# Cross-attention with rotary embedding, output projection and a 4-bit quantized dense layer

A Trainium2 kernel in raw Bass, and a series of changes to it. Each change is traced through the code, then its result is given.

The kernel programs five engines directly, and only named counting semaphores order one engine against another. Each fp32 operand is split in two: the scalar engine copies the high part, the vector or pool engine subtracts it to get the low part, and `products` sums three matmuls of these parts in PSUM. An opening phase builds keys and values in the banks of `BK_KV` and the first four query tiles in banks 2 and 3. Sixteen `attention` groups of eight units then overlap scores, softmax and the next query tiles, with weights passing through the two slots of `w_raw` and `wq_t`, counted by `raw_in`, `w_hi` and `w_lo`. The tail forms the output projection from seven block products over 16 pairs, and a dense layer with unpacked 4-bit weights, whose row tiles the sync engine stores as `ffn_added` counts them.

## The inputs

The reference program's inputs, by name, type and shape:

~~~text
x: float32 [8, 256, 1024]
ctx_4096: float32 [8, 256, 1024]
pos_BxS2: int32 [8, 256]
mask_BxSxS2_ik0: int32 [8, 256, 256]
L0_xattn_Wq: float32 [1024, 4096]
L0_xattn_Wk: float32 [1024, 1024]
L0_xattn_Wv: float32 [1024, 1024]
L0_xattn_Wo: float32 [4096, 1024]
L0_ffn_qweight: int32 [128, 1024]
L0_ffn_qzeros: int32 [8, 128]
L0_ffn_scales: float32 [8, 1024]
L0_ffn_bias: float32 [1024]
~~~

## The kernel

This version passes the check below. Parts that the changes do not touch are left out, as marked.

~~~python
from contextlib import ExitStack
import numpy as np
import concourse.bass as bass
from concourse import mybir
ALU = mybir.AluOpType
ACT = mybir.ActivationFunctionType
F32 = mybir.dt.float32
F32R = mybir.dt.float32r
I32 = mybir.dt.int32
U8 = mybir.dt.uint8
AX = mybir.AxisListType
P = 128
E = 1024
KT = E // P
B, S = 8, 256
H, KVH, D = 32, 8, 128
HD2 = D // 2
HALVES = 2
HB = B // HALVES
HT = HB * S
TT = HT // P
CT = 512
NW = 512
PAIRS = H // 2
UPG = 8
UNITS_B = HALVES * HB * PAIRS
TAIL = UNITS_B - HB
MAX_POS, THETA = 1024, 10000.0
SCALE = float(np.float32(1.0) / np.sqrt(np.float32(D)))
MASKED = -1e30
EPS = 1e-5
BITS = 4
NIB = 32 // BITS
GS = 128
L_M1, L_M7, L_M5, L_M2, L_M6, A11, A22 = range(7)
M1, M7, M4, M5, M3, M2, M6 = range(7)
BK_S, BK_Q, BK_T, BK_O = (0, 4), 2, 4, 6
BK_KV = (6, 7, 0, 1)
UNITS_A = 64
V_H0_N0, K_H0, V_H0_N1, V_H1_N1, K_H1, V_H1_N0 = 0, 8, 24, 32, 40, 56
TILES = ((0, 0), (1, 0), (0, 1), (1, 1))
C_H0, C_WV1, C_H1, C_WV0 = 0, 8, 12, 20
def rope_table():
    steps = np.arange(0, D, 2, dtype=np.float32) / np.float32(D)
    inv_freq = np.float32(1) / np.power(THETA, steps.astype(np.float64)).astype(np.float32)
    freqs = np.arange(MAX_POS, dtype=np.float32)[:, None] * inv_freq[None]
    cos = np.cos(freqs.astype(np.float64)).astype(np.float32)
    sin = np.sin(freqs.astype(np.float64)).astype(np.float32)
    return np.concatenate([cos, cos, sin, -sin], axis=1)
def build(nc, x, ctx_t, x_tiles, x_pieces, pos, mask, wq, wk, wv, wo, qweight, qzeros, scales, bias, table, ident, out):
    x_rows = x.rearrange("b s e -> (b s) e").rearrange("(r p) e -> r p e", p=P)
    o_rows = out.rearrange("b s e -> (b s) e").rearrange("(r p) e -> r p e", p=P)
    mask_rows = mask.rearrange("(h b) (q p) k -> h p b q k", p=P, b=HB)
    with ExitStack() as stack:
        def sem(name):
            return stack.enter_context(nc.semaphore(name))
        def dram(name, shape):
            return nc.dram_tensor(name, shape, F32, kind="Internal").ap()
        def sb(name, shape, dt):
            return stack.enter_context(nc.sbuf_tensor(name, shape, dt))
# ... lines 61 to 72 left out
        ps = stack.enter_context(nc.psum_tensor("ps", [P, 8, NW], F32))
        with ExitStack() as early:
            def sb_ab(name, shape, dt):
                return early.enter_context(nc.sbuf_tensor(name, shape, dt))
# ... lines 77 to 89 left out
        with ExitStack() as late:
            def sb_c(name, shape, dt):
                return late.enter_context(nc.sbuf_tensor(name, shape, dt))
# ... lines 93 to 187 left out
        def products(eng, dst, left, right, ks, first, last):
            for k in ks:
                lh, ll = left(k)
                rh, rl = right(k)
                eng.matmul(dst, lh, rh, start=(k == first), stop=False)
                eng.matmul(dst, lh, rl, start=False, stop=False)
                mm = eng.matmul(dst, ll, rh, start=False, stop=(k == last))
            return mm
# ... lines 196 to 201 left out
        def stores_before(k):
            return (k // 4) * 16
        def row_tile(r):
            tset, half, bb, qt = r // 8, r // 4 % 2, r // 2 % 2, r % 2
            return (half * HB + bb * 2 + tset) * 2 + qt
        M_LEFT = (L_M1, L_M7, A22, L_M5, A11, L_M2, L_M6)
        RIGHT_SUMS = {M1: ALU.add, M7: ALU.add, M4: ALU.subtract, M3: ALU.subtract, M6: ALU.add}
        EVEN, ODD = 0, 8
        M_TO = {M1: ((ODD, 1, ALU.add),),
# ... lines 211 to 213 left out
                M3: ((EVEN, 1, ALU.add), (ODD, 1, ALU.add)),
                M2: ((ODD, 0, ALU.add), (ODD, 1, ALU.subtract)),
                M6: ((ODD, 1, ALU.add),)}
        def spared(m):
            return len(M_TO[m]) == 2, sum(len(M_TO[i]) == 2 for i in range(m))
        def rights_in(s):
            n = s // 2 + 1
            return (n + min(n, PAIRS // 2)) * 16
        def sums_before(s):
            m, p = s // PAIRS, s % PAIRS
            return sum(PAIRS for i in range(m) if i in RIGHT_SUMS) + (p if m in RIGHT_SUMS else 0)
        STEPS = 7 * PAIRS
        DENSE_AT = (25, 28, 34, 37, 40, 43, 54, 57)
        @block.sync
        def _(sp):
            sp.dma_start(identity[:, :], ident).then_inc(ident_in, 16)
            def load_ring(item):
                if item >= 2:
                    sp.wait_ge(c_lo, item - 1)
                if C_WV1 <= item < C_H1:
                    sp.dma_start(cring_wv[item % 2], wv[1, item - C_WV1]).then_inc(c_in[item % 2], 16)
                elif item >= C_WV0:
                    sp.dma_start(cring_wv[item % 2], wv[0, item - C_WV0]).then_inc(c_in[item % 2], 16)
                else:
                    t = item if item < TT else item - C_H1 + TT
                    sp.dma_start(cring[item % 2], ctx_t[t]).then_inc(c_in[item % 2], 16)
            def load_head(i, src):
                if i >= 2:
                    sp.wait_ge(w_lo, i - 1)
                sp.dma_start(w_raw[i % 2], src).then_inc(raw_in[i % 2], 16)
            def load_rows(t):
                if t >= 2:
                    sp.wait_ge(ln_chain, 2 * t - 2)
                sp.dma_start(xring[t % 2][:, :], x_rows[t]).then_inc(x_in[t % 2], 16)
            def load_piece(i):
                if i < 2:
                    sp.wait_ge(ln_chain, 4 * TT)
                elif i >= 4:
                    sp.wait_ge(xc_stored[i % 4], 16)
                sp.dma_start(x_pair[i % 4], x_pieces[i]).then_inc(x_in[i % 4], 16)
            def store_piece(i):
                sp.wait_ge(x_centred, i + 1)
                sp.dma_start(xc_dram[i], x_pair[i % 4]).then_inc(xc_stored[i % 4], 16)
            def load_tile(t):
                if t < 4:
                    sp.wait_ge(xc_stored[t], 32)
                else:
                    sp.wait_ge(x_lo, t - 3)
                sp.dma_start(x_tile[t % 4], x_tiles[t]).then_inc(x_in[t % 4], 16)
            load_ring(0)
            for a in range(4):
                sp.dma_start(wv_raw[a], wv[0, a]).then_inc(wv_in[a], 16)
            load_ring(1)
            sp.dma_start(idx[:, :], pos).then_inc(pos_in, 16)
            for t in range(2, 5):
                load_ring(t)
            for i in range(2):
                sp.wait_ge(wv_lo, i + 1)
                load_head(i, wk[i])
                load_ring(5 + i)
            sp.dma_start(mask_i, mask_rows[0]).then_inc(mask_in, 16)
            load_ring(7)
# ... lines 276 to 374 left out
            def attention(G, half, first=False, last=False, switch=False):
                g, nh = (0, 1) if switch else (G - half * 8 + 1, half)
                for u8 in range(UPG):
                    par, b = u8 // 4, u8 % 4
                    p = (G - half * 8) * 2 + par
                    tail = last and par == 1
                    if first and 2 <= u8 <= 5:
                        load_next(u8 - 2)
                    if switch and u8 in (3, 4, 5):
                        load_next((4, 5, 7)[u8 - 3])
                    if last and u8 == 1:
                        load_step(0)
                        load_step(1)
                    if b < 2 and not (last and par == 0) and not last:
                        src = wq[(2 * (p + 2) + b) % H] if switch else wq[G * 4 + (2 * par + 4 + b - 32 * half)]
                        sp.wait_ge(w_lo, G * 4 + (2 * par + b + 19))
                        sp.dma_start(w_raw[b], src).then_inc(raw_in[b], 16)
                    if not last and par == 1:
                        sp.wait_ge(s_done, G * 16 + (2 * u8 + 2))
                        load_k(g, b, nh)
                    if u8 < 3 and not first:
                        sp.wait_ge(av_done, G * UPG + (u8 - 2))
                        hold(sp)
                        load_v(G - half * 8, u8 + 1, half)
                    if u8 == 7 and not last:
                        sp.wait_ge(av_done, G * UPG + 5)
                        hold(sp)
                        load_v(g, 0, nh)
                    if not tail:
                        store_squares(G, u8)
                    if switch and u8 == 4:
                        load_next(6)
                    if switch and u8 in (3, 5):
                        c = (u8 - 3) // 2
                        sp.wait_ge(q_rot, 62 + 2 * c)
                        sp.dma_start(rope[:, c, :, :], rope_dram[1, c]).then_inc(rope_in[c], 16)
                    qq = (u8 - 4) // 2
                    if not (first and qq < 0):
                        if u8 % 2 == 0:
                            store_outputs(G * 4 + qq, G * 2 + qq // 2, qq % 2)
                        else:
                            store_sums(G * 4 + qq, G * 2 + qq // 2, qq % 2)
                    if not tail:
                        load_turned(G, u8, first=first and u8 < 2)
                if last:
                    load_step(2)
                    load_step(3)
            def load_step(s):
                m, p = s // PAIRS, s % PAIRS
                if s < 2:
                    sp.wait_ge(x_lo, TT)
                    sp.wait_ge(w_lo, 80)
                    for i in range(2):
                        sp.wait_ge(o_stored[i], (17 + s) * 32)
# ... lines 429 to 437 left out
                if m == M1:
                    sp.dma_start(raw[:, 0:NW], wo[p, 0, :, 0:NW]).then_inc(right_in[s % 2], 16)
                    sp.dma_start(raw[:, NW:E], wo[p, 1, :, NW:E]).then_inc(right_in[s % 2], 16)
                elif m in (M7, M6):
                    sp.dma_start(raw[:, :], wo[p, 1 if m == M7 else 0]).then_inc(right_in[s % 2], 16)
                elif m == M4:
                    sp.dma_start(blocks, wo[p, :, :, 0:NW].rearrange("j d c -> d j c")).then_inc(right_in[s % 2], 16)
                elif m == M3:
                    sp.dma_start(blocks, wo[p, :, :, NW:E].rearrange("j d c -> d j c")).then_inc(right_in[s % 2], 16)
                elif m == M5:
                    sp.dma_start(raw[:, 0:NW], wo[p, 1, :, NW:E]).then_inc(right_in[s % 2], 16)
                else:
                    sp.dma_start(raw[:, 0:NW], wo[p, 0, :, 0:NW]).then_inc(right_in[s % 2], 16)
            attention(0, 0, first=True)
            with sp.Fori(1, 7) as G:
# ... lines 453 to 457 left out
            for s in range(4, STEPS):
# ... lines 459 to 465 left out
                if s < 20:
                    r = (s - 4 + 8) % 16
                    sp.dma_start(rows[:, r, :], x_rows[row_tile(r)]).then_inc(rows_in[r // 8], 16)
                if s == 20:
                    sp.dma_start(packed, qweight).then_inc(dense_in, 16)
                if s == 21:
                    sp.dma_start(scale_rows, scales.rearrange("r (a n) -> r a n", a=1).broadcast_to([KT, P // KT, E])
                                 ).then_inc(dense_in, 16)
                if s == 22:
                    sp.dma_start(zero_words[:, :],
                                 qzeros.rearrange("g (a w) -> g a w", a=1).broadcast_to([KT, P // KT, E // NIB])
                                 ).then_inc(dense_in, 16)
                if s == 23:
                    sp.dma_start(bias_rows[:, :], bias.rearrange("(a n) -> a n", a=1).broadcast_to([P, E])
                                 ).then_inc(bias_in, 16)
            for r in range(16):
                if r < 15:
                    sp.wait_ge(ffn_added, 2 * r + 2)
                    sp.dma_start(o_rows[row_tile(r)], rows[:, r, :]).then_inc(out_stored, 16)
                else:
                    for n in range(2):
                        sp.wait_ge(ffn_added, 2 * r + n + 1)
                        sp.dma_start(o_rows[row_tile(r)][:, n * NW:(n + 1) * NW], rows[:, r, n * NW:(n + 1) * NW]
                                     ).then_inc(out_stored, 16)
            sp.wait_ge(out_stored, 17 * 16)
        @block.tensor
        def _(pe):
            pe.wait_ge(ident_in, 16)
            def kv_bank(k):
                if k >= 4:
                    if is_value(k - 4):
                        pe.wait_ge(kv_lo, k - 3)
                    else:
                        pe.wait_ge(k_rot, keys_before(k - 4) + 1)
                return ps[:, BK_KV[k % 4], :]
            def value_unit(k, items=None, first=False):
                t = k % TT
# ... lines 503 to 511 left out
            def key_unit(k, head):
                c = k % 2
                if c == 0:
                    pe.wait_ge(w_lo, head + 1)
                products(pe, kv_bank(k), lambda i: [wq_t[:, head % 2, i, l, :] for l in range(2)],
                         lambda i: [act_v[:, l, i, c * CT:(c + 1) * CT] for l in range(2)],
# ... lines 518 to 550 left out
            def query(pair, i, part, m, pieces=None):
                j, c = i % 2, i // 2
                if part == 0:
                    if i < 2:
                        pe.wait_ge(w_lo, pair * 2 + (17 + j))
                    pe.wait_ge(q_rot, m - 1)
                for k0 in (4 * part, 4 * part + 2):
                    if pieces is not None:
                        pe.wait_ge(next_lo, pieces + k0 // 2 + 1)
                    mm = products(pe, ps[:, BK_Q + j, :], lambda k: [wq_t[:, j, k, l, :] for l in range(2)],
                                  lambda k: [act_v[:, l, k, c * CT:(c + 1) * CT] for l in range(2)],
                                  range(k0, k0 + 2), 0, KT - 1)
                if part == 1:
                    mm.then_inc(q_done, 1)
            def score(G, u8, first=False, fresh=False):
                par, b = u8 // 4, u8 % 4
                c = b // 2
                if first:
                    pe.wait_ge(q_lo, 2)
                elif b % 2 == 0:
                    pe.wait_ge(q_lo, G * UPG + (4 * par + 2 * c + 2))
                if par == 0:
                    pe.wait_ge(k_in[b], G * 16 + 16)
                if not fresh:
                    pe.wait_ge(max_done, G * 16 + (2 * u8 - 2))
                for j in range(2):
                    for qt in range(2):
                        q0 = b % 2 * S + qt * P
                        mm = products(pe, ps[:, BK_S[u8 % 2] + j, qt * S:(qt + 1) * S],
                                      lambda k: [q_parts[:, c, j, l, q0:q0 + P] for l in range(2)],
                                      lambda k: [k_parts[:, b, l, :] for l in range(2)], [0], 0, 0)
                    mm.then_inc(s_done, 1)
            def weigh(G, u8, fresh=False, tail=False):
                par, b = u8 // 4, u8 % 4
                if par == 0:
# ... lines 586 to 609 left out
            def attention(G, first=False, switch=False, last=False):
                for u8 in range(UPG):
                    i, pair = u8 % 4, G * 2 + (u8 // 4 + 1)
                    if u8 < UPG - 1:
                        score(G, u8 + 1, fresh=first and u8 == 0)
                    elif not last:
                        score(G + 1, 0)
                    if last and u8 >= 4:
                        if u8 < 6:
                            weigh(G, u8 - 2)
                        if u8 > 4:
                            weigh(G, u8 - 1, tail=True)
                        turn(u8)
                        continue
                    pieces = 2 * (u8 - 4) if switch and u8 in (4, 6) else None
                    query(pair, i, 0, G * UPG + (u8 + 4), pieces)
                    if u8 >= 2:
                        weigh(G, u8 - 2, fresh=first and u8 < 4)
                    elif not first:
                        weigh(G - 1, UPG + u8 - 2)
                    query(pair, i, 1, G * UPG + (u8 + 4), pieces)
            pe.wait_ge(x_lo, TT // 2)
            for m, (j, c) in enumerate(TILES):
                if m == 2:
                    pe.wait_ge(x_lo, TT)
                if c == 0:
                    pe.wait_ge(w_lo, 17 + j)
                if m >= 2:
                    pe.wait_ge(q_rot, m - 1)
                if m == 3:
                    pe.wait_ge(kv_lo, UNITS_A)
                    score(0, 0, first=True, fresh=True)
                products(pe, ps[:, BK_Q + m % 2, :], lambda k: [wq_t[:, j, k, l, :] for l in range(2)],
                         lambda k: [act_v[:, l, k, c * CT:(c + 1) * CT] for l in range(2)],
                         range(KT), 0, KT - 1).then_inc(q_done, 1)
            attention(0, first=True)
            with pe.Fori(1, 7) as G:
                attention(G)
            attention(7, switch=True)
            with pe.Fori(8, 15) as G:
                attention(G)
            attention(15, last=True)
            def block_step(m, p, s, slot):
                pe.wait_ge(left_lo, s + 1)
                pe.wait_ge(right_lo, s + 1)
                ends = isinstance(p, int) and p == PAIRS - 1
                begins = isinstance(p, int) and p == 0
                onto = m == M7
# ... lines 658 to 694 left out
            def dense(r):
                pe.wait_ge(y_lo, 2 * r + 2)
                for n in range(2):
# ... lines 698 to 700 left out
                    else:
                        pe.wait_ge(ffn_added, 2 * (r - 2) + n + 1)
                    products(pe, ps[:, bank, :], lambda k: [x2t[r % 2][:, l, k, :] for l in range(2)],
                             lambda k: [w_parts[:, k, l, n * NW:(n + 1) * NW] for l in range(2)],
# ... lines 705 to 714 left out
        def _(act):
# ... lines 716 to 726 left out
            def head_hi(i, count, freed=None):
                act.wait_ge(raw_in[i % 2], count)
                if freed is not None:
                    act.wait_ge(*freed)
                act.activation(wq_t[:, i % 2, :, 0, :], w_raw[i % 2], ACT.Copy).then_inc(w_hi, 1)
# ... lines 732 to 815 left out
            def query_hi(tile, m, scored=None):
                j, c = tile
                act.wait_ge(q_sum, m + 1)
                if scored is not None:
                    act.wait_ge(s_done, scored)
                act.activation(q_parts[:, c, j, 0, :], rope_tmp[:, 0, :], ACT.Copy).then_inc(q_hi, 1)
# ... lines 822 to 830 left out
            def scaled(G, u8):
                par = u8 % 2
                act.wait_ge(inv_ready, G * UPG + (u8 + 1))
                for j in range(2):
                    for qt in range(2):
                        e = act.activation(probs[:, par, j, qt, :], probs[:, par, j, qt, :], ACT.Copy,
                                           scale=inv_sum[:, par, j, qt:qt + 1])
                e.then_inc(p_ready, 1)
# ... lines 839 to 851 left out
            def step_hi(s):
                if s < 2:
                    act.wait_ge(q_done, 128)
                else:
                    act.wait_ge(step_done, s - 1)
# ... lines 857 to 860 left out
                else:
                    act.wait_ge(right_in[s % 2], rights_in(s))
                act.activation(b_parts[:, s % 2, 0, :], wraw[s % 2][:, 0:NW], ACT.Copy).then_inc(right_hi, 1)
            def attention(G, first=False, last=False, switch=False):
                for u8 in range(UPG):
                    b = u8 % 4
                    tail = last and u8 >= 4
                    if b == 0 and not tail:
                        head_hi(1, G * 32 + (u8 // 4 * 16 + 10 * 16), (q_done, G * UPG + (u8 + 4)))
                    if b == 3 and not last:
                        head_hi(0, G * 32 + (u8 // 4 * 16 + 11 * 16), (q_done, G * UPG + (u8 + 4)))
                    if switch and 2 <= u8 <= 6:
                        for i in ((0, 1), (2,), (3,), (4, 5), (6, 7))[u8 - 2]:
                            split_next(i)
                    if not (last and u8 >= 5):
                        i = (u8 + 3) % 4
                        scored = G * 16 + (2 * (u8 + 1 - i) + (0 if i < 2 else 4))
                        query_hi(TILES[i], G * UPG + (u8 + 3), None if first and u8 == 0 else scored)
                    if u8 < UPG - 1:
                        nxt, nG = u8 + 1, G
                    else:
                        nxt, nG = 0, G + 1
                    if not (last and u8 == UPG - 1):
                        if last and u8 > 4:
                            act.wait_ge(tail_turned, u8 - 4)
                        elif not (first and u8 == 0):
                            act.wait_ge(squared, G * UPG + u8)
                        exponents(nG, nxt)
                    if last and u8 <= 4 or not last:
                        if u8 > 0:
                            turned_hi(G, u8 - 1, first=first and u8 < 3)
                        elif not first:
                            turned_hi(G - 1, UPG - 1)
                    if tail:
                        tail_high(u8)
                    if last and u8 in (5, 6):
                        step_hi(u8 - 5)
                    if not (last and u8 == UPG - 1):
                        scaled(nG, nxt)
            act.wait_ge(ident_in, 16)
            act.activation(row_sum[:, 0, 0, 0:1], identity[:, 0:1], ACT.Exp)
            query_hi(TILES[0], 0)
            query_hi(TILES[1], 1)
            head_hi(0, 10 * 16, (q_done, 3))
            query_hi(TILES[2], 2)
            exponents(0, 0)
            scaled(0, 0)
            act.wait_ge(rope_stored, 32)
            attention(0, first=True)
            with act.Fori(1, 7) as G:
                attention(G)
            attention(7, switch=True)
            with act.Fori(8, 15) as G:
                attention(G)
            attention(15, last=True)
            def dense_hi(i):
                if i == 0:
                    for s in range(2):
                        act.wait_ge(o_stored[s], 32 * 32)
                    act.wait_ge(sums_stored, 64 * 16)
                act.wait_ge(wf_full, i + 1)
                act.activation(w_parts[:, i, 0, :], w_full, ACT.Copy).then_inc(wf_hi, 1)
# ... lines 923 to 925 left out
                for i in range(8):
                    if i < 7:
                        act.wait_ge(m_done, 7 * m + i + 1)
                    else:
                        act.wait_ge(step_done, (m + 1) * PAIRS)
                    act.activation(spare[:, i, :], ps[:, i, :], ACT.Copy).then_inc(m_spared, 1)
            for s in range(2, STEPS):
                step_hi(s)
                if s % PAIRS == 0:
                    two, n = spared(s // PAIRS - 1)
                    if two:
                        product_copied(s // PAIRS - 1, n)
                if s - 1 in DENSE_AT:
                    dense_hi(DENSE_AT.index(s - 1))
                if s == 92:
                    act.wait_ge(ln_var, 2)
                    act.activation(ln_tmp[:, 1, 0:8], ln_tmp[:, 0, 0:8], ACT.Sqrt).then_inc(ln_root, 1)
            def dense_fill_hi(f):
                r, k = f // 2, 4 * (f % 2)
                act.wait_ge(y_done, f + 1)
                if r < 2:
                    act.wait_ge(step_done, STEPS - 1 + r)
                else:
                    act.wait_ge(ffn_done, 2 * (r - 1))
                act.activation(x2t[r % 2][:, 0, k:k + 4, :], ps[:, f % 2, :].rearrange("p (k t) -> p k t", k=4),
                               ACT.Copy).then_inc(y_hi, 1)
# ... lines 952 to 957 left out
        def _(dve):
            chain = [0]
            def ring_lo(item):
# ... lines 961 to 965 left out
                else:
                    t = item % TT if item < TT else item - C_H1
                    dst, hi, src = (act_v[:, 1, :, t * P:(t + 1) * P], act_v[:, 0, :, t * P:(t + 1) * P],
                                    cring[item % 2])
                dve.tensor_tensor(dst, src, hi.bitcast(F32), ALU.subtract).then_inc(c_lo, 1)
            def head_lo(i):
                dve.wait_ge(w_hi, i + 1)
                dve.tensor_tensor(wq_t[:, i % 2, :, 1, :], w_raw[i % 2], wq_t[:, i % 2, :, 0, :].bitcast(F32),
                                  ALU.subtract).then_inc(w_lo, 1)
            def value_lo(k):
                dve.wait_ge(kv_hi, k + 1)
                dve.tensor_tensor(kv_out[k % 4][:, 1, :], ps[:, BK_KV[k % 4], :], kv_out[k % 4][:, 0, :].bitcast(F32),
                                  ALU.subtract).then_inc(kv_lo, 1)
            def rotate(tmp, bank, c, done):
                dve.tensor_tensor(tmp[:, 0, :], ps[:, bank, :], rope[:, c, 0, :], ALU.mult)
# ... lines 981 to 990 left out
            def key_rot(k):
                dve.wait_ge(kv_done, k + 1)
                dve.wait_ge(kv_lo, k - 1)
                rotate(rope_half[k % 2], BK_KV[k % 4], k % 2, k_rot)
            def key_lo(k):
                dve.wait_ge(kv_hi, k + 1)
                dve.scalar_tensor_tensor(kv_out[k % 4][:, 1, :], rope_half[k % 2][:, 0, :], SCALE,
                                         kv_out[k % 4][:, 0, :].bitcast(F32), ALU.mult, ALU.subtract).then_inc(kv_lo, 1)
            def tile_stats(t, src):
                for n in range(2):
# ... lines 1001 to 1101 left out
            def query_rot(bank, c, m, first=False):
                dve.wait_ge(q_done, m + 1)
                if not first:
                    dve.wait_ge(q_lo, m)
                rotate(rope_tmp, BK_Q + bank, c, q_rot)
# ... lines 1107 to 1122 left out
            def inverse_sum(G, u8):
                par = u8 % 2
                dve.wait_ge(exp_done, G * 16 + (2 * u8 + 2))
                dve.reciprocal(inv_sum[:, par, :, :], row_sum[:, par, :, :]).then_inc(inv_ready, 1)
# ... lines 1127 to 1136 left out
            def out_copy(G, u8, fresh=False):
# ... lines 1138 to 1142 left out
                dve.tensor_copy(o_buf[:, slot, par, :, :].rearrange("p j (q a i) -> p (j q) a i", q=2, a=4),
                                ps[:, BK_O + par, :].rearrange("p (a n i) -> p n a i", a=4, n=4)).then_inc(o_copied, 1)
            def next_head_lo(j, count):
                dve.wait_ge(w_hi, count)
                dve.tensor_tensor(wq_t[:, j, :, 1, :], w_raw[j], wq_t[:, j, :, 0, :].bitcast(F32),
                                  ALU.subtract).then_inc(w_lo, 1)
            def tail_low(u8):
                for kt in range(2):
# ... lines 1151 to 1155 left out
            def attention(G, half, first=False, switch=False, fresh_masks=False, last=False):
                for u8 in range(UPG):
                    b = u8 % 4
                    tail = last and u8 >= 4
                    if not (last and u8 >= 5):
                        if switch and u8 in (5, 7):
                            dve.wait_ge(rope_in[(u8 - 5) // 2], 32)
                        query_rot((u8 + 3) % 2, TILES[(u8 + 3) % 4][1], G * UPG + (u8 + 3))
                    if not tail:
                        transpose_squares(G, u8)
                    if switch and u8 == 6:
                        rest_of_next(6)
                    if switch and u8 == 7:
                        set_mask(0, 1)
                    if u8 < UPG - 1:
                        nxt, nG, nh = u8 + 1, G, half
                    else:
                        nxt, nG, nh = 0, G + 1, 1 if switch else half
                    if not (last and u8 == UPG - 1):
                        masked(nG, nxt, nh, fresh=first and u8 == 0 or last and nxt >= 6)
                    if switch and u8 in (2, 4, 5, 6):
                        rest_of_next((0, None, 3, 4, 7)[u8 - 2])
                    if b == 0 and not tail:
                        next_head_lo(1, G * 4 + (2 * (u8 // 4) + 20))
                    if b == 3 and not last:
                        next_head_lo(0, G * 4 + (2 * (u8 // 4) + 21))
                    if tail:
                        if u8 < 6:
                            out_copy(G, u8 - 2)
                        if u8 > 4:
                            out_copy(G, u8 - 1)
                    elif u8 >= 2:
                        out_copy(G, u8 - 2, fresh=first and u8 < 6)
                    elif not first:
                        out_copy(G - 1, UPG + u8 - 2)
                    if not (last and u8 == UPG - 1):
                        inverse_sum(nG, nxt)
                    if switch and u8 in (2, 3, 5):
                        rest_of_next((1, 2, None, 5)[u8 - 2])
                    if switch and u8 == 7:
                        set_mask(1, 1)
                    if fresh_masks and u8 < 2:
                        set_mask(2 + u8, 1)
                    if last and u8 in (6, 7):
                        step_lo(u8 - 6)
                    if tail:
                        tail_low(u8)
            dve.wait_ge(x_centred, 8)
            for b in range(HB):
                set_mask(b, 0)
            for c in range(2):
                dve.wait_ge(rope_in[c], 16)
            for m in range(3):
                query_rot(m % 2, TILES[m][1], m, first=(m == 0))
            masked(0, 0, 0, fresh=True)
            next_head_lo(0, 19)
            inverse_sum(0, 0)
            attention(0, 0, first=True)
            with dve.Fori(1, 7) as G:
                attention(G, 0)
            attention(7, 0, switch=True)
            attention(8, 1, fresh_masks=True)
            with dve.Fori(9, 15) as G:
                attention(G, 1)
            attention(15, 1, last=True)
            out_copy(15, UPG - 1)
            def product_out(m):
                two, before = spared(m)
                for i in range(8):
# ... lines 1225 to 1234 left out
                    else:
                        dve.tensor_tensor(dst, dst, ps[:, i, :], ALU.subtract).then_inc(m_out, 1)
            def product_again(m, i):
                base, n, op = M_TO[m][1]
                dst = rows[:, base + i, n * NW:(n + 1) * NW]
                dve.tensor_tensor(dst, dst, spare[:, i, :], op).then_inc(m_added, 1)
            def dense_full(i):
                if i > 0:
                    dve.wait_ge(wf_lo, i)
                dve.tensor_scalar(w_full.bitcast(I32), packed, BITS * i, 2 ** BITS - 1, ALU.logical_shift_right,
                                  ALU.bitwise_and).then_inc(dq_step, 1)
                dve.wait_ge(dq_step, 2 * i + 1)
                dve.tensor_tensor(w_full, w_full.bitcast(I32), zeros_f, ALU.subtract).then_inc(dq_step, 1)
                dve.wait_ge(dq_step, 2 * i + 2)
                dve.tensor_tensor(w_full, w_full, scale_rows, ALU.mult).then_inc(wf_full, 1)
            def dense_lo(i):
                dve.wait_ge(wf_hi, i + 1)
                dve.tensor_tensor(w_parts[:, i, 1, :], w_full, w_parts[:, i, 0, :].bitcast(F32),
                                  ALU.subtract).then_inc(wf_lo, 1)
            def y_normalize(r):
                if r >= 4:
                    dve.wait_ge(y_done, 2 * (r - 4) + 2)
                dve.tensor_scalar(xn[r % 4].rearrange("p (j r) -> p j r", j=NIB),
                                  rows[:, r, :].rearrange("p (r j) -> p j r", j=NIB),
                                  mean_var[:, r, 0:1], inv_std[:, r:r + 1], ALU.subtract, ALU.mult).then_inc(y_norm, 1)
            def row_stats(r):
                tile_stats(r, rows[:, r, :])
            for s in range(2, STEPS):
# ... lines 1263 to 1270 left out
                if s > PAIRS and 2 <= s % PAIRS < 6:
                    if spared(s // PAIRS - 1)[0]:
                        for i in range(2):
                            product_again(s // PAIRS - 1, 2 * (s % PAIRS - 2) + i)
                if s == 24:
                    dve.wait_ge(dense_in, 48)
                    for i in range(NIB):
                        dve.tensor_scalar(zeros_f.rearrange("p (w i) -> p w i", i=NIB)[:, :, i], zero_words[:, :],
                                          BITS * i, 2 ** BITS - 1, ALU.logical_shift_right,
                                          ALU.bitwise_and).then_inc(z_step, 1)
                if s == 25:
                    dve.wait_ge(z_step, NIB)
                if s in DENSE_AT:
                    dense_full(DENSE_AT.index(s))
                if s - 1 in DENSE_AT:
                    dense_lo(DENSE_AT.index(s - 1))
                if 82 <= s < 90:
                    row_stats(s - 82)
                if s == 92:
                    inverse_std(1, 0, 8)
                if 94 <= s < 98:
                    y_normalize(s - 94)
            product_out(M6)
            def dense_fill_lo(f):
                r, k = f // 2, 4 * (f % 2)
                dve.wait_ge(y_hi, f + 1)
                dve.tensor_tensor(x2t[r % 2][:, 1, k:k + 4, :], ps[:, f % 2, :].rearrange("p (k t) -> p k t", k=4),
                                  x2t[r % 2][:, 0, k:k + 4, :].bitcast(F32), ALU.subtract).then_inc(y_lo, 1)
            for f in range(4):
                dense_fill_lo(f)
            for r in range(16):
# ... lines 1302 to 1306 left out
                for n in range(2):
# ... lines 1308 to 1310 left out
                    dst = rows[:, r, n * NW:(n + 1) * NW]
                    dve.tensor_tensor(dst, ps[:, 2 + 2 * (r % 2) + n, :], dst, ALU.add).then_inc(ffn_added, 1)
                if r + 2 < 16:
                    dense_fill_lo(2 * (r + 2))
# ... lines 1315 to 1318 left out
        def _(pool):
# ... lines 1320 to 1324 left out
            def rope_sum(tmp, wait, value, done):
                pool.wait_ge(wait, value)
                pool.tensor_tensor(tmp[:, 0, :], tmp[:, 0, :], tmp[:, 1, :], ALU.add).then_inc(done, 1)
# ... lines 1328 to 1339 left out
            def centre_piece(i):
                pool.wait_ge(x_in[i % 4], (8 if i % 4 < 2 else 0) * 16 + (i // 4 + 1) * 16)
                c = i // 4
                mean = moments[1][:, 0, c * CT:(c + 1) * CT].rearrange("p (a t) -> p a t", a=1).broadcast_to([P, 2, CT])
                pool.tensor_tensor(x_pair[i % 4], x_pair[i % 4], mean, ALU.subtract).then_inc(x_centred, 1)
            def centre_tile(t):
                pool.wait_ge(x_in[t % 4], (10 if t % 4 < 2 else 2) * 16 + (t // 4 + 1) * 16)
                mean = moments[0][:, 0, t * P:(t + 1) * P].rearrange("p (a t) -> p a t", a=1).broadcast_to([P, KT, P])
                pool.tensor_tensor(x_tile[t % 4], x_tile[t % 4], mean, ALU.subtract).then_inc(x_centred, 1)
            pool.wait_ge(idx_ready, 1)
            gather(0)
# ... lines 1351 to 1357 left out
                rope_sum(rope_half[u % 2], k_rot, 16 + u + 1, k_sum)
                if 2 <= u < 10:
                    centre_piece(u - 2)
                elif 11 <= u < 15:
                    centre_tile(u - 11)
            for t in range(4, TT):
                centre_tile(t)
            def query_lo(tile, m):
                j, c = tile
                pool.wait_ge(q_hi, m + 1)
                pool.tensor_tensor(q_parts[:, c, j, 1, :], rope_tmp[:, 0, :], q_parts[:, c, j, 0, :].bitcast(F32),
                                   ALU.subtract).then_inc(q_lo, 1)
            def turned_lo(G, u8):
                pool.wait_ge(pt_hi, G * UPG + (u8 + 1))
                hi, lo = [probs_t[u8 % 2][:, l, :, :, :].rearrange("p a k n -> p (a k n)") for l in range(2)]
                pool.tensor_tensor(lo, pt_raw[:, u8 % 2, :], hi.bitcast(F32), ALU.subtract).then_inc(pt_lo, 1)
            def combine(q, slot, part, fresh=False):
                a11, a12, a21, a22 = [o_buf[:, slot, a, j, :] for a in range(2) for j in range(2)]
                if part == 0:
                    pool.wait_ge(o_copied, q * 2 + 2)
                    if not fresh:
                        pool.wait_ge(sums_stored, q * 16)
                    pool.tensor_tensor(s_sums[:, L_M1, :], a11, a22, ALU.add)
                    pool.tensor_tensor(s_sums[:, L_M7, :], a12, a22, ALU.subtract)
                else:
                    pool.tensor_tensor(s_sums[:, L_M5, :], a11, a12, ALU.add)
                    pool.tensor_tensor(s_sums[:, L_M2, :], a21, a22, ALU.add)
                    pool.tensor_tensor(s_sums[:, L_M6, :], a21, a11, ALU.subtract).then_inc(comb_done, 1)
            def step_lo(s):
                pool.wait_ge(right_hi, s + 1)
                pool.tensor_tensor(b_parts[:, s % 2, 1, :], wraw[s % 2][:, 0:NW], b_parts[:, s % 2, 0, :].bitcast(F32),
                                  ALU.subtract).then_inc(right_lo, 1)
            def right_summed(s):
                m = s // PAIRS
# ... lines 1392 to 1395 left out
                if m == M4:
                    one, two = two, one
                pool.tensor_tensor(wraw[s % 2][:, 0:NW], one, two, RIGHT_SUMS[m]).then_inc(right_sum, 1)
            def attention(G, first=False, last=False):
                for u8 in range(UPG):
                    if not (last and u8 >= 6):
                        if u8 >= 2:
                            turned_lo(G, u8 - 2)
                        elif not first:
                            turned_lo(G - 1, UPG + u8 - 2)
                    if not (last and u8 >= 5):
                        rope_sum(rope_tmp, q_rot, G * UPG + (u8 + 4), q_sum)
                    qq = (u8 - 4) // 2
                    if not (first and qq < 0):
                        combine(G * 4 + qq, qq % 2, u8 % 2, fresh=first and qq == 0)
                    if not (last and u8 >= 5):
                        query_lo(TILES[(u8 + 3) % 4], G * UPG + (u8 + 3))
                    if last and u8 in (2, 3):
                        right_summed(u8 - 2)
                    if last and u8 in (6, 7):
                        step_lo(u8 - 6)
            for m in range(3):
                rope_sum(rope_tmp, q_rot, m + 1, q_sum)
                query_lo(TILES[m], m)
            attention(0, first=True)
            with pool.Fori(1, 7) as G:
                attention(G)
            attention(7)
            with pool.Fori(8, 15) as G:
                attention(G)
            attention(15, last=True)
            right_summed(2)
            for s in range(2, STEPS):
                step_lo(s)
                if s + 1 < STEPS:
                    right_summed(s + 1)
                if s in (3, 4, 6, 7):
# ... lines 1433 to 1435 left out
            for r in range(16):
                pool.wait_ge(y_norm, r + 1)
                pool.tensor_tensor(rows[:, r, :], rows[:, r, :], bias_rows[:, :], ALU.add).then_inc(biased, 1)
_INS = ["x", "ctx_4096", "x_tiles", "x_pieces", "pos_BxS2", "mask_BxSxS2_ik0", "L0_xattn_Wq", "L0_xattn_Wk", "L0_xattn_Wv",
        "L0_xattn_Wo", "L0_ffn_qweight", "L0_ffn_qzeros", "L0_ffn_scales", "L0_ffn_bias"]
# ... lines 1441 to 1453 left out
def kernel(**inputs):
# ... lines 1455 to 1460 left out
    args = [nc.dram_tensor(name, a.shape, mybir.dt.from_np(a.dtype), kind="ExternalInput").ap()
            for name, a in arrays.items()]
    out = nc.dram_tensor("out", (B, S, E), F32, kind="ExternalOutput").ap()
# ... lines 1464 to 1467 left out
~~~

## The check

Each version is built for the chip and then run in the instruction-level simulator with its race detector on. The run must end, and the outputs must be finite and agree with the reference within bounds. A version can fail by a data race (a PSUM bank conflict among them), a semaphore race, a deadlock, NaN or inf, wrong values, a read of memory that it has not written, or a refusal by the build. The simulator fills memory that was never written with NaN and refuses most reads of bytes that still belong to an earlier tile.

## Change 1, to the kernel above

~~~diff
--- before.py
+++ after.py
@@ -636,12 +636,11 @@
                     pe.wait_ge(w_lo, 17 + j)
                 if m >= 2:
                     pe.wait_ge(q_rot, m - 1)
-                if m == 3:
-                    pe.wait_ge(kv_lo, UNITS_A)
-                    score(0, 0, first=True, fresh=True)
                 products(pe, ps[:, BK_Q + m % 2, :], lambda k: [wq_t[:, j, k, l, :] for l in range(2)],
                          lambda k: [act_v[:, l, k, c * CT:(c + 1) * CT] for l in range(2)],
                          range(KT), 0, KT - 1).then_inc(q_done, 1)
+            pe.wait_ge(kv_lo, UNITS_A)
+            score(0, 0, first=True, fresh=True)
             attention(0, first=True)
             with pe.Fori(1, 7) as G:
                 attention(G)
~~~

The change moves the tensor engine's wait on `kv_lo` and the first `score(0, 0)` from before the fourth opening query product to after it. Two things are to be checked: whether the fourth product's bank `BK_Q + 1` and its operands `wq_t` and `act_v` are ready without the `kv_lo` wait, and whether no engine must see `s_done` from that score before `q_rot` can reach 2.

`BK_Q` is 2, so the product at `m == 3` writes bank 3. `BK_KV = (6, 7, 0, 1)` does not contain it, and its earlier product, `m == 1`, is covered by `pe.wait_ge(q_rot, m - 1)` at 2. `TILES[3]` is `(1, 1)`: head slot 1 was awaited at `m == 1` as `w_lo` 18, and `act_v` at `m == 2` as `x_lo` 8. Slot 1 is next overwritten by `head_hi(1, ...)`, which waits for `q_done` 4, this product's own increment. None of this rests on `kv_lo`. That wait still precedes the score, whose banks 0 and 1 are the ones shared with `BK_KV`.

`q_rot` reaches 2 in `query_rot` for tile 1, which waits for `q_done` 2 and `q_lo` 1. That `q_lo` needs pool's first `rope_sum`, then `query_hi(TILES[0], 0)`, then pool's first `query_lo`. The opening `query_hi` calls pass no `scored`, so they skip `s_done`. The scalar engine issues them ahead of `exponents(0, 0)`, and the vector engine issues three `query_rot` calls ahead of `masked(0, 0, 0, fresh=True)`. The fourth product therefore needs no score.

Verdict: it passes the check.

Result: the version passed the check.

## Change 2, to the kernel above

~~~diff
--- before.py
+++ after.py
@@ -479,15 +479,9 @@
                     sp.dma_start(bias_rows[:, :], bias.rearrange("(a n) -> a n", a=1).broadcast_to([P, E])
                                  ).then_inc(bias_in, 16)
             for r in range(16):
-                if r < 15:
-                    sp.wait_ge(ffn_added, 2 * r + 2)
-                    sp.dma_start(o_rows[row_tile(r)], rows[:, r, :]).then_inc(out_stored, 16)
-                else:
-                    for n in range(2):
-                        sp.wait_ge(ffn_added, 2 * r + n + 1)
-                        sp.dma_start(o_rows[row_tile(r)][:, n * NW:(n + 1) * NW], rows[:, r, n * NW:(n + 1) * NW]
-                                     ).then_inc(out_stored, 16)
-            sp.wait_ge(out_stored, 17 * 16)
+                sp.wait_ge(ffn_added, 2 * r + 2)
+                sp.dma_start(o_rows[row_tile(r)], rows[:, r, :]).then_inc(out_stored, 16)
+            sp.wait_ge(out_stored, 16 * 16)
         @block.tensor
         def _(pe):
             pe.wait_ge(ident_in, 16)
@@ -566,7 +560,7 @@
                 par, b = u8 // 4, u8 % 4
                 c = b // 2
                 if first:
-                    pe.wait_ge(q_lo, 2)
+                    pe.wait_ge(q_lo, 3)
                 elif b % 2 == 0:
                     pe.wait_ge(q_lo, G * UPG + (4 * par + 2 * c + 2))
                 if par == 0:
~~~

The change stores the last output row tile in one transfer instead of two, and makes the first `score` wait for `q_lo` at 3 instead of 2. Two things are to be checked: whether `q_lo` reaches 3 without anything issued after that wait on the tensor engine, and whether `ffn_added` at `2 * r + 2` covers both halves of row tile 15 with `out_stored` ending at exactly `16 * 16`.

The first score stands in `if m == 3:`, behind three issued products, so `q_done` reaches 3 without it. `query_rot` for tile 2 waits for `q_done` 3 and `q_lo` 2, and pool's third `rope_sum` follows. The scalar engine passes `head_hi(0, 10 * 16, (q_done, 3))` before `query_hi(TILES[2], 2)`. Its tenth load into `w_raw[0]` is head 18, for which `load_head` asks `w_lo` 17, and the tensor engine already passed 18 at `m == 1`. `exponents(0, 0)` and `masked(0, 0, 0, fresh=True)` come after these calls. Pool's third `query_lo` then makes `q_lo` 3, with nothing behind the new wait.

The vector engine finishes each row tile in two halves of 512 columns, each adding 1 to `ffn_added`. At `r` = 15, `2 * r + 2` is 32, the total of 16 × 2, so both halves are final. Sixteen transfers add 16 each to `out_stored`, which is 256. The Trainium skill's page "DMA: Bandwidth & Descriptors" says only the full 16 means a transfer has landed, and 256 needs all sixteen.

Verdict: it passes the check.

Result: the version passed the check.

## Change 3, on top of change 2

~~~diff
--- before.py
+++ after.py
@@ -38,6 +38,7 @@
 BK_KV = (6, 7, 0, 1)
 UNITS_A = 64
 V_H0_N0, K_H0, V_H0_N1, V_H1_N1, K_H1, V_H1_N0 = 0, 8, 24, 32, 40, 56
+FIRST_TILES = ((0, 0), (0, 1), (1, 0), (1, 1))
 TILES = ((0, 0), (1, 0), (0, 1), (1, 1))
 C_H0, C_WV1, C_H1, C_WV0 = 0, 8, 12, 20
 def rope_table():
@@ -223,7 +224,6 @@
             m, p = s // PAIRS, s % PAIRS
             return sum(PAIRS for i in range(m) if i in RIGHT_SUMS) + (p if m in RIGHT_SUMS else 0)
         STEPS = 7 * PAIRS
-        DENSE_AT = (25, 28, 34, 37, 40, 43, 54, 57)
         @block.sync
         def _(sp):
             sp.dma_start(identity[:, :], ident).then_inc(ident_in, 16)
@@ -623,19 +623,18 @@
                         weigh(G - 1, UPG + u8 - 2)
                     query(pair, i, 1, G * UPG + (u8 + 4), pieces)
             pe.wait_ge(x_lo, TT // 2)
-            for m, (j, c) in enumerate(TILES):
-                if m == 2:
+            for m, (j, c) in enumerate(FIRST_TILES):
+                if m == 1:
                     pe.wait_ge(x_lo, TT)
                 if c == 0:
                     pe.wait_ge(w_lo, 17 + j)
                 if m >= 2:
                     pe.wait_ge(q_rot, m - 1)
-                if m == 3:
-                    pe.wait_ge(kv_lo, UNITS_A)
-                    score(0, 0, first=True, fresh=True)
                 products(pe, ps[:, BK_Q + m % 2, :], lambda k: [wq_t[:, j, k, l, :] for l in range(2)],
                          lambda k: [act_v[:, l, k, c * CT:(c + 1) * CT] for l in range(2)],
                          range(KT), 0, KT - 1).then_inc(q_done, 1)
+            pe.wait_ge(kv_lo, UNITS_A)
+            score(0, 0, first=True, fresh=True)
             attention(0, first=True)
             with pe.Fori(1, 7) as G:
                 attention(G)
@@ -893,10 +892,10 @@
                         scaled(nG, nxt)
             act.wait_ge(ident_in, 16)
             act.activation(row_sum[:, 0, 0, 0:1], identity[:, 0:1], ACT.Exp)
-            query_hi(TILES[0], 0)
-            query_hi(TILES[1], 1)
-            head_hi(0, 10 * 16, (q_done, 3))
-            query_hi(TILES[2], 2)
+            query_hi(FIRST_TILES[0], 0)
+            head_hi(0, 10 * 16, (q_done, 2))
+            query_hi(FIRST_TILES[1], 1)
+            query_hi(FIRST_TILES[2], 2)
             exponents(0, 0)
             scaled(0, 0)
             act.wait_ge(rope_stored, 32)
@@ -929,8 +928,8 @@
                     two, n = spared(s // PAIRS - 1)
                     if two:
                         product_copied(s // PAIRS - 1, n)
-                if s - 1 in DENSE_AT:
-                    dense_hi(DENSE_AT.index(s - 1))
+                if s >= 26 and s % 3 == 2 and s < 50:
+                    dense_hi((s - 26) // 3)
                 if s == 92:
                     act.wait_ge(ln_var, 2)
                     act.activation(ln_tmp[:, 1, 0:8], ln_tmp[:, 0, 0:8], ACT.Sqrt).then_inc(ln_root, 1)
@@ -1200,9 +1199,8 @@
             for c in range(2):
                 dve.wait_ge(rope_in[c], 16)
             for m in range(3):
-                query_rot(m % 2, TILES[m][1], m, first=(m == 0))
+                query_rot(m % 2, FIRST_TILES[m][1], m, first=(m == 0))
             masked(0, 0, 0, fresh=True)
-            next_head_lo(0, 19)
             inverse_sum(0, 0)
             attention(0, 0, first=True)
             with dve.Fori(1, 7) as G:
@@ -1274,10 +1272,11 @@
                                           ALU.bitwise_and).then_inc(z_step, 1)
                 if s == 25:
                     dve.wait_ge(z_step, NIB)
-                if s in DENSE_AT:
-                    dense_full(DENSE_AT.index(s))
-                if s - 1 in DENSE_AT:
-                    dense_lo(DENSE_AT.index(s - 1))
+                if 25 <= s < 49:
+                    if s % 3 == 1:
+                        dense_full((s - 25) // 3)
+                    if s % 3 == 2:
+                        dense_lo((s - 26) // 3)
                 if 82 <= s < 90:
                     row_stats(s - 82)
                 if s == 92:
~~~

The change reorders the opening query tiles by `FIRST_TILES`, moves the first `score` after them, drops `next_head_lo(0, 19)` and respaces the dense steps. Two things are to be checked: whether pool's opening `query_lo` calls name the same tile as `query_hi` for each `rope_tmp`, and whether `wq_t[:, 0, :, 1, :]` is written and `w_lo` counted for head 18 before `query` reads it.

`query_hi(FIRST_TILES[1], 1)` writes the high part of tile `(0, 1)`, while pool still calls `query_lo(TILES[m], m)`, and `TILES[1]` is `(1, 0)`. Pool therefore subtracts a high part that the scalar engine writes only at its third tile, and tile 2 is mispaired likewise. This is a fault, but `q_lo` is counted as usual, so engines go on, and the wrong values would count once the run reached the comparison of outputs.

`head_hi(0, 10 * 16, (q_done, 2))` raises `w_hi` to 19, and no line now subtracts that head, so `w_lo` stays 18. At `u8 == 0` the vector engine's `next_head_lo(1, 20)` makes it 19. `query` for pair 1, `i` = 0, passes on that with the old low part, and `q_done` becomes 5.

The `query` with `i` = 1 waits for `w_lo` 20. The next increment is `next_head_lo(0, 21)` at `u8 == 3`, behind the vector engine's `query_rot` at `u8 == 2`, which waits for `q_done` 6. Only that same `query` gives 6. Pool at `q_rot` 6, scalar at `q_sum` 6 and sync at `w_lo` 20 stop behind this circle.

Verdict: it deadlocks.

Result: the version deadlocked.

~~~text
DeadlockException: Deadlock detected!
simulate(): machine quiescent with 17 timeline(s) still parked — deadlock:
  core 0 I-10302: parked on SemWait { wait: SyncWait { sync_type: semaphore, id: 189, ant_name: Some("q_done"), wait_mode: sem_ge_imm, wait_value: Some(6), wait_reg: None }, receive_overhead_ns: 11 }
  core 0 I-12422: parked on SemWait { wait: SyncWait { sync_type: semaphore, id: 190, ant_name: Some("q_rot"), wait_mode: sem_ge_imm, wait_value: Some(6), wait_reg: None }, receive_overhead_ns: 35 }
  core 0 I-12424: parked on DeviceAcquire { device: Engine { engine: Pool, component: WAIT_STAGE }, role: OTHER, parts: DeviceParts { mask: 65535, mode: 0 } }
  core 0 I-12426: parked on DeviceAcquire { device: Engine { engine: Pool, component: WAIT_STAGE }, role: OTHER, parts: DeviceParts { mask: 65535, mode: 0 } }
[cut]
~~~
